# A change to a kernel

A Trainium2 kernel in raw Bass. Each change is traced through the code before it is run; then its result is given, and at the end why.

## The inputs

From the reference program:

~~~python
kernel_name = 'mk_conv_preact_d4_conv_nhwc768_r4_5d7ad4'
~~~

The reference program's inputs, by name, type and shape:

~~~text
x: float32 [8, 32, 32, 192]
L0_conv_w_qkv: float32 [192, 576]
L0_conv_b_qkv: float32 [576]
L0_conv_w_proj: float32 [192, 192]
L0_conv_b_proj: float32 [192]
L0_conv_rel_pos_h: float32 [63, 16]
L0_conv_rel_pos_w: float32 [63, 16]
L1_conv_registers: float32 [16, 192]
L1_conv_qkv_w: float32 [576, 192]
L1_conv_qkv_b: float32 [576]
L1_conv_out_w: float32 [192, 192]
L1_conv_out_b: float32 [192]
L2_conv_qkv_w: float32 [576, 192]
L2_conv_qkv_b: float32 [576]
L2_conv_proj_w: float32 [192, 192]
L2_conv_proj_b: float32 [192]
L2_conv_rel_pos_h: float32 [63, 16]
L2_conv_rel_pos_w: float32 [63, 16]
L3_conv_sin: float32 [32, 32, 16]
L3_conv_cos: float32 [32, 32, 16]
L3_conv_mask: float32 [12, 1024, 1024]
L3_conv_wq: float32 [192, 192]
L3_conv_bq: float32 [192]
L3_conv_wk: float32 [192, 192]
L3_conv_bk: float32 [192]
L3_conv_wv: float32 [192, 192]
L3_conv_bv: float32 [192]
L3_conv_lepe_w: float32 [5, 5, 1, 192]
L3_conv_lepe_b: float32 [192]
L3_conv_wo: float32 [192, 192]
L3_conv_bo: float32 [192]
~~~

## The kernel

This version passes the check below. Parts that the changes do not touch are left out, as marked.

~~~python
from contextlib import ExitStack
import numpy as np
import concourse.bass as bass
from concourse import mybir
# ... lines 5 to 11 stand in the diff
DIM = CHANNELS // HEADS
GROUPS = 3
G = HEADS // GROUPS
HALF = CHANNELS // 2
CHUNKS = TOKENS // P
TILES = CHUNKS * G
Q = 32
BANK = 512
# ... lines 20 to 28 left out
def alone(eng):
    eng.nop(nofuse=True)
def need(eng, sem, value, solo=False):
    if isinstance(value, int) and value <= 0:
        return
    eng.wait_ge(sem, value)
    if solo:
        alone(eng)
# ... lines 37 to 44 left out
def normalise_block(nc, sems, name, x_in, xn_out, stream_out, bias, gavg, lepe=None):
    with ExitStack() as ctx:
        def sb(n, shape):
            return ctx.enter_context(nc.sbuf_tensor(f"{name}_{n}", shape, F32))
        def sem(n):
            return sems.enter_context(nc.semaphore(f"{name}_{n}"))
        X2 = sb("x", [HALF, 2, 2, TOKENS])
        XN2 = sb("xn", [HALF, 2, 2, TOKENS])
        ST2 = sb("stream", [HALF, 2, 2, TOKENS])
# ... lines 54 to 75 left out
        if lepe:
            VP = sb("vpad", [HALF, 2, PAD, PAD])
            CV = sb("conv", [HALF, 2, TOKENS])
            wv_sb = sb("wv", [HALF, 2, CHANNELS])
            bv_sb = sb("bv", [HALF, 2])
# ... lines 81 to 95 left out
        def _(sp):
# ... lines 97 to 125 left out
        def _(eng):
            if lepe:
                nc.vector.memset(VP[:], 0.0).then_inc(pad_set, 1)
            def image(b, slot, last):
                X, XN, ST = X2[:, slot], XN2[:, slot], ST2[:, slot]
# ... lines 131 to 180 left out
        def _(pe):
            pe.wait_ge(loaded_c, 16 * consts)
            def image(b, slot, last):
                XN = XN2[:, slot]
# ... lines 185 to 207 left out
        def _(act):
# ... lines 209 to 211 left out
            def image(b, slot, last):
                X, ST = X2[:, slot], ST2[:, slot]
# ... lines 214 to 232 left out
def attend_block(nc, sems, name, kind, xn, stream, w, ident):
    rel, window, rotary = kind == "rel", kind == "window", kind == "rotary"
    KTOK = TOKENS + (P if window else 0)
    VC = KTOK // P
    KEYS = KEYS_W if window else TOKENS
    SLOTS = 4 if window else 2
    PROBS = 2 if rotary else 4
    PTSLOTS = 5 if rotary else 8
    UNITS = GROUPS * IMAGES
    YS = 1 if rotary else 2
    LAG = 0 if rotary else 1
    WIDTHS = [BANK, BANK] + ([P] if window else [])
    PIECES = len(WIDTHS)
    STARTS = [BANK * i for i in range(PIECES)]
    with ExitStack() as ctx:
        def sb(n, shape, dt=F32):
            return ctx.enter_context(nc.sbuf_tensor(f"{name}_{n}", shape, dt))
        def sem(n):
            return sems.enter_context(nc.semaphore(f"{name}_{n}"))
        S = ctx.enter_context(nc.psum_tensor(f"{name}_S", [P, SLOTS, KEYS], F32))
# ... lines 253 to 255 left out
        ident_sb = sb("ident", [P, P])
        wo_sb = sb("wo", [P, CHANNELS])
        wv_sb = sb("wv", [HALF, 2, G * DIM])
        bv_sb = sb("bv", [G * DIM, 1])
        XTOK = BANK if rotary else KTOK
        X = sb("X", [HALF, 2, XTOK])
        PTS = sb("PTS", [P, PTSLOTS, KEYS])
        OSB = sb("OSB", [P, BANK])
        Y = sb("Y", [HALF, YS, BANK])
        VT = OSB[0:G * DIM, :] if rotary else sb("VT", [G * DIM, BANK])[:]
        V = sb("V", [P, 2, VC, G, DIM])
# ... lines 267 to 269 left out
        inverse = sb("inverse", [P, TILES // 2])
# ... lines 271 to 275 left out
            QC = sb("QC", [DIM, G, TOKENS])
# ... lines 277 to 279 left out
            tab_w = sb("tab_w", [DIM, 2 * SIDE - 1])
        else:
            QQ = sb("QQ", [DIM * len(PAIRS), G, TOKENS], BF16)
        whole = sb("whole", [P, BANK])
        inverse_wide = (whole if rotary else sb("inverse_wide", [P, BANK]))[:].rearrange("p (t x) -> p t x", x=Q)
# ... lines 285 to 308 left out
        consts_loaded = sem("consts_loaded")
        loaded = sem("loaded")
# ... lines 311 to 313 left out
        moved = sem("moved") if rel else None
        rel_moved = sem("rel_moved") if rel else None
        REL_MOVES = 8
        split = sem("split")
# ... lines 318 to 328 left out
        s_ready = sem("s_ready")
        max_done = sem("max_done")
        exp_done = sem("exp_done")
        turned = sem("turned")
        evac_dve, evac_act = sem("evac_dve"), sem("evac_act")
        pv_done = sem("pv_done")
        o_out = sem("o_out")
        wo_loaded = sem("wo_loaded")
        y_stored = [sem(f"y_stored{s}") for s in range(YS)]
# ... lines 338 to 340 left out
        LOADS = NW + (3 if rotary else 1)
# ... lines 342 to 355 left out
        jobs = []
        def job(step, pe, dve=(), act=()):
            jobs.append((step, pe, list(dve), list(act)))
        def project(w_sb, rows, half):
            def run(n, par):
                cols = slice(STARTS[half], STARTS[half] + WIDTHS[half])
                if rotary:
                    cols = slice(0, BANK)
                    if half == 1:
                        nc.tensor.wait_ge(loaded_more, 16 * 3 * (n + 1))
                        alone(nc.tensor)
                for k in range(2):
                    last = nc.tensor.matmul(M[0:rows, 0:cols.stop - cols.start], w_sb[:, k, :], X[:, k, cols],
                                            start=k == 0, stop=k == 1)
                return last
            return run
# ... lines 372 to 381 left out
            def place(par):
                return nc.scalar.copy(V[:, par, 4 * half:4 * half + blocks, :, :],
                                      M[:, 0:64 * blocks].rearrange("p (j h d) -> p j h d", h=G, d=DIM))
# ... lines 385 to 401 left out
                    lambda par: nc.vector.tensor_scalar(whole[:], M[:], weights["bqk"][:, 0:1], None, ALU.add)])
# ... lines 403 to 596 left out
            def unit(hg, b):
                n = hg * IMAGES + b + 2
                store_outputs(hg, b, 0)
                if rel:
                    split_pieces(n)
                    store_outputs(hg, b, 1)
                    split_relative(n)
                else:
                    store_outputs(hg, b, 1)
                    split_pieces(n)
# ... lines 607 to 760 left out
        def _(eng):
# ... lines 762 to 794 left out
            def row_max(u, t):
# ... lines 796 to 803 left out
                if window:
                    add = mask_sb[:, 0 if c == 0 else 2 if c == CHUNKS - 1 else 1, :]
                else:
                    add = mask_sb[:, g, c, :]
# ... lines 808 to 860 left out
        def _(act):
# ... lines 862 to 867 left out
            def tail(n, half, which):
# ... lines 869 to 874 left out
            def exponential(u, t):
                T = TILES * u + t
# ... lines 877 to 879 left out
                src = S[:, t % SLOTS, :] if rel else PROB[:, t % PROBS, :]
                nc.scalar.activation(PROB[:, t % PROBS, :], src, ACT.Exp, bias=nmax[:, t % 4:t % 4 + 1],
                                     scale=1.0 if rel else -1.0, accum_out=sums[:, t:t + 1]).then_inc(exp_done, 1)
            def evacuate(u, par, t):
# ... lines 884 to 886 left out
                act.wait_ge(turned, TURNS * (TILES * u + t + 1))
# ... lines 888 to 890 left out
                nc.scalar.copy(PTS[:, pts_slot(par, t), k0:k0 + BANK], PT[:, 1, :]).then_inc(evac_act, 1)
            def outputs(u, half):
                act.wait_ge(pv_done, CHUNKS * u + 4 * half + 4)
                nc.scalar.copy(OSB[:], O[:]).then_inc(o_out, 1)
# ... lines 895 to 913 left out
            def epilogue():
                n = UNITS - 1
                outputs(n, 1)
                tail(n, 1, 1)
                tail(n, 1, 2)
            pairs(act, prologue, body, epilogue)
# ... lines 920 to 943 stand in the diff
    def base(u, k):
        started = tally([n for n, _ in START], k)
        if isinstance(u, int) and u == 0:
# ... lines 947 to 950 left out
    def upto(u, n, k):
        mine = used(u)
        return base(u, k) + tally(mine[:mine.index(n) + 1], k)
    def begun(n, v, k):
        return tally([m for m, _ in START[:START.index((n, v)) + 1]], k)
# ... lines 956 to 996 stand in the diff
        rows_moved = [sem(f"rows{h}_moved") for h in range(2)]
        nm_moved = sem("nm_moved")
        t_ready = sem("t_ready")
        t_dve, t_act = sem("t_dve"), sem("t_act")
        s_ready, s_done = sem("s_ready"), sem("s_done")
        nm_ready = sem("nm_ready")
# ... lines 1003 to 1015 stand in the diff
                for b in range(first):
                    body(hg, b, b % 2)
                with eng.Fori(first // 2, IMAGES // 2) as p:
                    for par in range(2):
                        body(hg, 2 * p + par, par)
        block = ctx.enter_context(nc.Block())
        @block.sync
# ... lines 1023 to 1091 stand in the diff
                    alone(sp)
                    rows(v, 1 - par, 0)
                    if not early:
                        sp.wait_ge(t_ready, upto(u, ("st", STEPS - 1, 1, 1), "pe"))
                        alone(sp)
                    keys(v, 1 - par)
                    rows(v, 1 - par, 1)
# ... lines 1099 to 1166 stand in the diff
            prologue()
            body(0, 0)
            body(1, 1)
# ... lines 1170 to 1182 left out
        def _(pe):
            def free(u, *names):
                latest = {}
                for n in names:
# ... lines 1187 to 1195 left out
                    for k in ("act", "dve") if started else (kind(ORDER[i]),):
                        at = -1 if started else i - (0 if v is u else len(ORDER))
                        if k not in latest or at > latest[k][0]:
                            latest[k] = at, base(0, k) if started else upto(v, ORDER[i], k)
                waits = {k: value for k, (_, value) in latest.items()}
                for k, value in waits.items():
                    pe.wait_ge(out_of[k], value)
            def transposed(u, par, s, pr):
# ... lines 1204 to 1252 stand in the diff
                alone(pe)
                for a in range(8):
                    for half in range(2):
                        x = 8 * r + a
                        at = 64 * half
# ... lines 1258 to 1263 left out
                                             QC[:, :, SIDE * i:SIDE * i + SIDE], start=True, stop=True)
                last.then_inc(t_ready, 1)
            def turn_max(u, qh, to):
# ... lines 1267 to 1287 stand in the diff
                        pe.wait_ge(t_dve, ready)
                        pe.wait_ge(wo_loaded, 16 * (u + 1))
                    alone(pe)
                    last = nc.tensor.matmul(T[0:HALF, to], wo_sb[:, m * HALF:(m + 1) * HALF], OSB[:], start=True, stop=True)
                last.then_inc(t_ready, 1)
            def job(u, par, n):
                if n not in used(u):
                    return
# ... lines 1296 to 1304 stand in the diff
                    turn_max(u, 1, to)
                elif n == "nm0":
                    turn_max(u + 1, 0, to)
                else:
                    half = int(n[-2] if n[:2] == "wo" else n[-1])
                    which = "wo" + n[-1] if n[:2] == "wo" else n[:3]
                    tail(u - half, half, which, to, upto(u, f"inv{half}", "dve") if which == "wo0" else None)
# ... lines 1312 to 1320 stand in the diff
                    if n == "nm0":
                        for m in range(8):
                            for pr in range(2):
# ... lines 1324 to 1332 stand in the diff
                    for pr in range(2):
                        straight(0, 0, m, pr)
            def body(u, par):
                for s in range(STEPS):
                    w_, wpar, m = maxed(u, par, s)
# ... lines 1338 to 1353 left out
        def _(eng):
            def row_max(w_, m, pr):
                c, kh = divmod(m, 2)
                qh, c = divmod(c, 4)
                eng.wait_ge(s_ready, 64 * w_ + 4 * m + 2 * pr + 2)
                nc.vector.tensor_reduce(nmp[:, qh, c, 2 * pr:2 * pr + 2, kh], S[:, pr], AX.X, ALU.max).then_inc(s_done, 1)
# ... lines 1360 to 1382 stand in the diff
                ins.then_inc(t_dve, 1)
            def prologue():
                nc.vector.memset(factor[0:64], 1.0)
# ... lines 1386 to 1393 stand in the diff
                    if n == "nm0":
                        for m in range(8):
# ... lines 1396 to 1412 stand in the diff
                    if not (is_last(u) and s >= STEPS - AHEAD):
                        for pr in range(2):
# ... lines 1415 to 1423 stand in the diff
            def exponential(u, s, pr, sd):
                act.wait_ge(t_ready, upto(u, ("st", s, pr, sd), "pe"))
                if pr == 0 and sd == 0:
                    need(act, pv_done, STEPS * u + s - PRING + 1, solo=True)
                nc.scalar.activation(PROB[:, s % PRING, 2 * pr + sd], T[:, slot(("st", s, pr, sd))], ACT.Exp
                                     ).then_inc(t_act, 1)
            def outputs(u, half):
                act.wait_ge(pv_done, STEPS * u + CHUNKS * (half + 1))
                if half:
                    act.wait_ge(t_ready, upto(u, "wo01", "pe"))
                elif not isinstance(u, int) or u:
                    act.wait_ge(t_ready, upto(u, "wo11", "pe"))
                alone(act)
                nc.scalar.copy(OSB[:], O[:]).then_inc(o_out, 1)
# ... lines 1438 to 1447 stand in the diff
                    ins = nc.scalar.copy(Y[:, m], T[0:HALF, to])
# ... lines 1449 to 1459 stand in the diff
                    for pr in range(2):
                        for sd in range(2):
# ... lines 1462 to 1471 left out
def program(nc, a, out):
    def scratch(n):
        return nc.dram_tensor(n, (IMAGES, HALF, 2, TOKENS), F32).ap()
    xn = scratch("xn_scratch")
# ... lines 1476 to 1478 left out
    for i, kind in enumerate(("rel", "window", "rel", "rotary")):
# ... lines 1480 to 1482 left out
        normalise_block(nc, sems, f"n{i}", x, xn, streams[i], w["bo"], a["gavg"], lepe)
        if kind == "rel":
            attend_rel(nc, sems, f"a{i}", xn, streams[i], w, a["ident"])
        else:
            attend_block(nc, sems, f"a{i}", kind, xn, streams[i], w, a["ident"])
# ... lines 1488 to 1499 left out
def _layouts(inp):
# ... lines 1501 to 1512 left out
    for i in range(4):
        if i == 3:
            (wq, wk, wv), (bq, bk, bv) = qkv[3], bias[3]
        else:
            wq, wk, wv = (qkv[i][:, n * CHANNELS:(n + 1) * CHANNELS] for n in range(3))
            bq, bk, bv = (bias[i][n * CHANNELS:(n + 1) * CHANNELS] for n in range(3))
# ... lines 1519 to 1524 left out
        if i in (0, 2):
# ... lines 1526 to 1528 left out
            rw = inp[f"L{i}_conv_rel_pos_w"][::-1].T
            a[p + "tab_h"] = rh
# ... lines 1531 to 1539 stand in the diff
                    a[p + "w" + n] = np.concatenate([_by_group(turned(wq)), _by_group(turned(wk))], axis=-1)
                    a[p + "b" + n] = np.concatenate([by(turned(bq)), by(turned(bk))], axis=-1)[:, :, None]
# ... lines 1542 to 1576 left out
~~~

## The check

Each version is built for the chip and then run in the instruction-level simulator with its race detector on. The run must end, and the outputs must be finite and agree with the reference within bounds. A version can fail by a data race, a semaphore race, a deadlock, NaN or inf, wrong values, a read of memory that it has not written, or a refusal by the build. The simulator fills memory that was never written with NaN and refuses most reads of bytes that still belong to an earlier tile. The race detector takes semaphore waits and drains, with what follows from them, as order. Queue order serves between TensorE's matmuls and transposes, except in the row-tile case below; on another engine it does not order a compute instruction's write after an earlier compute instruction's read, whatever the distance. It also counts as data races, when nothing orders them, two engines on one PSUM bank and 32-partition quadrant, reads included; two matmuls from different row tiles of one tiling mode into one bank and quadrant; and two Pool instructions in which different Q7 cores both read or both write the same 16 partitions, the cores being counted from each operand's start partition. A wait on an engine's compute instruction covers its earlier compute instructions. Most reads of SBUF or PSUM bytes last written under another tensor's name are refused, padding included.

## Change 1, to the kernel above

~~~diff
--- before.py
+++ after.py
@@ -5,7 +5,7 @@
 ALU = mybir.AluOpType
 ACT = mybir.ActivationFunctionType
 AX = mybir.AxisListType
-F32, BF16 = mybir.dt.float32, mybir.dt.bfloat16
+F32, F32R, BF16 = mybir.dt.float32, mybir.dt.float32r, mybir.dt.bfloat16
 P = 128
 IMAGES, SIDE, CHANNELS, HEADS = 8, 32, 192, 12
 TOKENS = SIDE * SIDE
@@ -920,24 +920,28 @@
 def attend_rel(nc, sems, name, xn, stream, w, ident):
     UNITS = GROUPS * IMAGES
     STEPS = 2 * CHUNKS
-    RING, PRING = 3, 4
+    RING, PRING = 3, 2
+    VARIANTS = 4
+    EIGHT = SIDE // VARIANTS
+    SPLITS = 4
     AHEAD = 12
-    JOBS = {1: ("sel1", "qk0"), 2: ("inv1", "qk1"), 3: ("v",), 4: ("nm1", "wo10"), 5: ("wo11",), 6: ("rel0",),
-            8: ("rel1",), 9: ("sel0", "rel2"), 10: ("rel3",), 11: ("inv0",), 12: ("nm0", "wo00"), 13: ("wo01",)}
+    JOBS = {1: ("sel1", "qk0"), 2: ("inv1", "qk1"), 3: ("v",), 4: ("nm1",), 5: ("rel0",), 6: ("wo10",), 7: ("rel1", "wo11"),
+            9: ("sel0", "rel2"), 11: ("rel3", "inv0"), 12: ("nm0",), 13: ("wo00",), 14: ("wo01",)}
     ORDER = [n for s in range(STEPS) for n in
              [("st", s, pr, sd) for pr in range(2) for sd in range(2)] + list(JOBS.get(s, ()))]
     AT = {n: i for i, n in enumerate(ORDER)}
     BY_DVE = ("sel0", "sel1", "inv0", "inv1", "qk0", "qk1", "v")
+    BY_BOTH = ("nm0", "nm1", "rel0", "rel1", "rel2", "rel3")
     TAIL1 = {"sel1", "inv1", "wo10", "wo11"}
-    MADE = {"qk0", "qk1", "rel0", "rel1", "rel2", "rel3"}
-    SKIP = {0: TAIL1, UNITS - 2: MADE, UNITS - 1: MADE | {"v", "nm0"}, UNITS: set(ORDER) - TAIL1}
-    START = [("qk0", 0), ("qk1", 0)] + [(f"rel{r}", 0) for r in range(4)] + [("qk0", 1), ("qk1", 1), ("v", 0)] + [
-        (f"rel{r}", 1) for r in range(4)] + [("nm0", 0)]
+    MADE = {"qk0", "qk1", "v", "rel0", "rel1", "rel2", "rel3"}
+    SKIP = {0: TAIL1, UNITS - 2: MADE, UNITS - 1: MADE | {"nm0"}, UNITS: set(ORDER) - TAIL1}
+    START = [(n, v) for v in range(2) for n in ("qk0", "qk1", "v", "rel0", "rel1", "rel2", "rel3")] + [("nm0", 0)]
+    assert len(START) % RING == 0
     assert len(ORDER) % RING == 0
     def kind(n):
-        return "dve" if n in BY_DVE else "act"
+        return "dve" if n in BY_DVE + BY_BOTH else "act"
     def tally(names, k):
-        return sum(k in ("pe", kind(n)) for n in names)
+        return sum(k == "pe" or k == kind(n) or (k == "act" and n in BY_BOTH) for n in names)
     def used(u):
         skip = SKIP.get(u, ()) if isinstance(u, int) else ()
         return [n for n in ORDER if n not in skip]
@@ -956,41 +960,48 @@
     def slot(n):
         return AT[n] % RING
     with ExitStack() as ctx:
-        def sb(n, shape):
-            return ctx.enter_context(nc.sbuf_tensor(f"{name}_{n}", shape, F32))
+        def sb(n, shape, dt=F32):
+            return ctx.enter_context(nc.sbuf_tensor(f"{name}_{n}", shape, dt))
         def sem(n):
             return sems.enter_context(nc.semaphore(f"{name}_{n}"))
+        def plain(ap):
+            return ap.bitcast(F32)
         S = ctx.enter_context(nc.psum_tensor(f"{name}_S", [P, 2, 2, BANK], F32))
         T = ctx.enter_context(nc.psum_tensor(f"{name}_T", [P, RING, BANK], F32))
         O = ctx.enter_context(nc.psum_tensor(f"{name}_O", [P, BANK], F32))
-        QX = sb("QX", [P, 2, 2, 2, TOKENS])
-        KX = sb("KX", [P, 2, 2, TOKENS])
+        QV = sb("QV", [P, 2, 2, VARIANTS, TOKENS], F32R)
+        QW = sb("QW", [P, 2, 2, TOKENS], F32R)
+        KV = sb("KV", [P, 2, 2, TOKENS], F32R)
+        KW = sb("KW", [P, TOKENS], F32R)
         PROB = sb("PROB", [P, PRING, G, BANK])
         V = sb("V", [P, 2, CHUNKS, G, 2 * DIM])
-        X = sb("X", [HALF, 2, 2, TOKENS])
-        whole = sb("whole", [P, 2, TOKENS])
+        X = sb("X", [HALF, 2, TOKENS])
+        VS = sb("VS", [P, CHUNKS, G, DIM])
+        whole = sb("whole", [P, TOKENS])
+        part = [sb(f"part{i}", [P, TOKENS], F32R) for i in range(2)]
         QC = sb("QC", [DIM, G, TOKENS])
-        RL = sb("RL", [P, 4, BANK])
-        RF = sb("RF", [P, G, BANK])
+        RL = [sb(f"RL{i}", [P, 2, BANK], F32R) for i in range(2)]
+        RF = [sb(f"RF{i}", [P, G, BANK], F32R) for i in range(2)]
         OSB = sb("OSB", [P, BANK])
         Y = sb("Y", [HALF, 2, BANK])
         nmp = sb("nmp", [P, 2, 4, G, 2])
         nm = sb("nm", [P, 2, 4, G])
-        MR = sb("MR", [G, 2, BANK])
+        MR = [sb(f"MR{i}", [G, BANK], F32R) for i in range(2)]
         inverse = sb("inverse", [P, 4 * G])
         inverse_wide = sb("inverse_wide", [P, BANK])
         ident_sb = sb("ident", [P, P])
         tab_h = sb("tab_h", [DIM, 2 * SIDE - 1])
-        tab_w = sb("tab_w", [DIM, SIDE, SIDE])
+        tab_w = QC[:, 0].rearrange("p (x c) -> p x c", c=SIDE)
         tab_d = sb("tab_d", [DIM, SIDE, SIDE])
         factor = sb("factor", [P, 1])
-        wqk_sb = sb("wqk", [HALF, 2, 2, P])
-        bqk_sb = sb("bqk", [P, 2, 1])
-        wv_sb = sb("wv", [HALF, 2, 2, G * DIM])
-        bv_sb = sb("bv", [P, 2, G * DIM])
+        wqk_sb = sb("wqk", [HALF, 2, P])
+        bqk_sb = sb("bqk", [P, 1])
+        wv_sb = sb("wv", [HALF, 2, G * DIM])
+        bv_sb = sb("bv", [P, G * DIM])
         wo_sb = sb("wo", [P, CHANNELS])
         consts_loaded = sem("consts_loaded")
         set_up = sem("set_up")
+        ones_placed = sem("ones_placed")
         loaded = sem("loaded")
         qc_moved = sem("qc_moved")
         k_moved = sem("k_moved")
@@ -1003,13 +1014,17 @@
         pv_done = sem("pv_done")
         o_out = sem("o_out")
         permuted = sem("permuted")
+        split = sem("split")
+        v_placed = sem("v_placed")
         widened = sem("widened")
         wo_loaded = sem("wo_loaded")
         y_stored = [sem(f"y{s}_stored") for s in range(2)]
         out_of = {"act": t_act, "dve": t_dve}
-        LOADS, ROWS = 16 * 5, 16 * 12
+        LOADS, ROWS = 16 * 5, 16 * 32
+        KEY_ROWS, MAX_ROWS = 16 * 12, 16 * 8
+        MOVES = 8 * 4
         CONSTS = 16 * 5
-        SETUP = 3
+        SETUP = 5
         def images(eng, body):
             for hg in range(GROUPS):
                 first = 4 if hg == 0 else 0
@@ -1023,69 +1038,75 @@
         def _(sp):
             sp.dma_start(ident_sb[:], ident).then_inc(consts_loaded, 16)
             sp.dma_start(tab_h[:], w["tab_h"]).then_inc(consts_loaded, 16)
-            sp.dma_start(tab_w[:], w["tab_w"]).then_inc(consts_loaded, 16)
+            sp.dma_start(tab_w, w["tab_w"]).then_inc(consts_loaded, 16)
+            sp.dma_start(QC[:, 1], w["ones_h"]).then_inc(consts_loaded, 16)
+            sp.dma_start(whole[:], w["ones_w"]).then_inc(consts_loaded, 16)
+            sp.wait_ge(set_up, SETUP)
+            alone(sp)
             for sd in range(2):
-                sp.dma_start(KX[64 * sd:64 * sd + 64].rearrange("p a b t -> p (a b) t"),
-                             w["ones"].unsqueeze(1).to_broadcast([64, 4, TOKENS])).then_inc(consts_loaded, 16)
-            def load(hg, b, par):
-                sp.dma_start(X[:, par], xn[b]).then_inc(loaded, 16)
-                sp.dma_start(wqk_sb[:, par], w["wqk"][hg]).then_inc(loaded, 16)
-                sp.dma_start(bqk_sb[:, par], w["bqk"][hg]).then_inc(loaded, 16)
-                sp.dma_start(wv_sb[:, par], w["wv"][hg]).then_inc(loaded, 16)
-                sp.dma_start(bv_sb[:, par], w["bvb"][hg]).then_inc(loaded, 16)
+                sp.dma_start(plain(KV[64 * sd + 48:64 * sd + 64]).rearrange("p a b t -> p (a b) t"),
+                             plain(part[0][0:DIM]).unsqueeze(1).to_broadcast([DIM, 4, TOKENS])).then_inc(ones_placed, 16)
+            def load(hg, b):
+                sp.dma_start(X[:], xn[b]).then_inc(loaded, 16)
+                sp.dma_start(wqk_sb[:], w["wqk"][hg]).then_inc(loaded, 16)
+                sp.dma_start(bqk_sb[:], w["bqk"][hg]).then_inc(loaded, 16)
+                sp.dma_start(wv_sb[:], w["wv"][hg]).then_inc(loaded, 16)
+                sp.dma_start(bv_sb[:], w["bvb"][hg]).then_inc(loaded, 16)
             def lines(v, par, ready):
                 sp.wait_ge(t_dve, ready)
                 alone(sp)
                 for g in range(G):
-                    sp.dma_start(QC[:, g], whole[DIM * g:DIM * g + DIM, par]).then_inc(qc_moved, 16)
+                    sp.dma_start(QC[:, g], whole[DIM * g:DIM * g + DIM]).then_inc(qc_moved, 16)
             def maxima(u, par, qh, ready):
-                sp.wait_ge(t_act, ready)
+                sp.wait_ge(t_dve, ready)
                 alone(sp)
+                cols = slice(qh * BANK, (qh + 1) * BANK)
                 for g in range(G):
-                    row, cols = 64 * (g % 2) + 63, slice(qh * BANK, (qh + 1) * BANK)
-                    sp.dma_start(QX[row:row + 1, par, g // 2, :, cols],
-                                 MR[g:g + 1, qh].unsqueeze(1).to_broadcast([1, 2, BANK])).then_inc(nm_moved, 16)
+                    for i in range(2):
+                        row = 64 * (g % 2) + 32 * i + 31
+                        sp.dma_start(plain(QW[row:row + 1, par, g // 2, cols]), plain(MR[i][g:g + 1])
+                                     ).then_inc(nm_moved, 16)
             def rows(v, par, half):
                 cols = slice(half * BANK, (half + 1) * BANK)
+                done = rows_moved[half]
+                for g in range(G):
+                    to = QV[64 * (g % 2):64 * (g % 2) + 64, par, g // 2, :, cols]
+                    for j, i in enumerate((0, 1, 0)):
+                        sp.dma_start(plain(to[DIM * j:DIM * j + DIM]), plain(part[i][DIM * g:DIM * g + DIM, cols]).unsqueeze(
+                            1).to_broadcast([DIM, VARIANTS, BANK])).then_inc(done, 16)
                 for sd in range(2):
-                    for j in range(2):
-                        sp.dma_start(QX[64 * sd:64 * sd + 16, par, :, j, cols],
-                                     RF[64 * half + 16 * j:64 * half + 16 * j + 16, sd:G:2]).then_inc(rows_moved[half], 16)
-                    for pr in range(2):
-                        sp.dma_start(QX[64 * sd + 32:64 * sd + 64, par, pr, :, cols],
-                                     RF[64 * half + 32:64 * half + 64, 2 * pr + sd].unsqueeze(1).to_broadcast([32, 2, BANK])
-                                     ).then_inc(rows_moved[half], 16)
-                    for pr in range(2):
-                        g = 2 * pr + sd
-                        sp.dma_start(QX[64 * sd + 16:64 * sd + 32, par, pr, :, cols],
-                                     whole[DIM * g:DIM * g + DIM, par, cols].unsqueeze(1).to_broadcast([DIM, 2, BANK])
-                                     ).then_inc(rows_moved[half], 16)
+                    for i in range(2):
+                        for j in range(VARIANTS):
+                            at, of = 64 * sd + 48 + EIGHT * i, 64 * half + EIGHT * j
+                            sp.dma_start(plain(QV[at:at + EIGHT, par, :, j, cols]),
+                                         plain(RF[i][of:of + EIGHT, sd:G:2])).then_inc(done, 16)
+                        at, of = 64 * sd + Q * i, 64 * half + Q
+                        sp.dma_start(plain(QW[at:at + Q, par, :, cols]), plain(RF[i][of:of + Q, sd:G:2])).then_inc(done, 16)
             def keys(v, par):
                 for g in range(G):
-                    at = 64 * (g % 2) + 16
-                    sp.dma_start(KX[at:at + DIM, par, g // 2], whole[64 + DIM * g:64 + DIM * g + DIM, par]
-                                 ).then_inc(k_moved, 16)
+                    for j, i in enumerate((0, 0, 1)):
+                        at, of = 64 * (g % 2) + DIM * j, 64 + DIM * g
+                        sp.dma_start(plain(KV[at:at + DIM, par, g // 2]), plain(part[i][of:of + DIM])).then_inc(k_moved, 16)
             def section(n, par, bring):
                 v, u = n - 1, n - 3
                 fixed = isinstance(n, int)
                 made, early, turned = not fixed or n <= UNITS, fixed and n <= 2, not fixed or 2 < n < UNITS + 2
                 if made:
                     lines(v, 1 - par, begun("qk1", v, "dve") if early else upto(u, "qk1", "dve"))
-                if not early:
-                    maxima(u, 1 - par, 1, upto(u, "nm1", "act"))
                 if bring:
-                    if early:
-                        need(sp, t_dve, begun("v", 0, "dve") if n == 2 else 0)
-                    else:
-                        sp.wait_ge(t_dve, upto(u, "v", "dve"))
+                    sp.wait_ge(t_dve, begun("v", v, "dve") if early else upto(u, "v", "dve"))
                     alone(sp)
                     bring()
+                if not early:
+                    maxima(u, 1 - par, 1, upto(u, "nm1", "dve"))
                 if early and n == 2:
-                    maxima(0, 0, 0, begun("nm0", 0, "act"))
+                    maxima(0, 0, 0, begun("nm0", 0, "dve"))
                 elif turned:
-                    maxima(n - 2, par, 0, upto(u, "nm0", "act"))
+                    maxima(n - 2, par, 0, upto(u, "nm0", "dve"))
                 if made:
-                    sp.wait_ge(permuted, 16 * (v + 1))
+                    sp.wait_ge(permuted, MOVES * (v + 1))
+                    alone(sp)
+                    sp.wait_ge(split, SPLITS * (v + 1))
                     alone(sp)
                     if not early:
                         sp.wait_ge(t_ready, upto(u, ("st", CHUNKS - 1, 1, 1), "pe"))
@@ -1099,68 +1120,103 @@
             def image(hg, b, par):
                 n = hg * IMAGES + b
                 if isinstance(n, int) and n == 0:
-                    load(0, 0, 0)
+                    load(0, 0)
                 else:
-                    section(n, par, lambda: load(hg, b, par))
+                    section(n, par, lambda: load(hg, b))
             images(sp, image)
             for n in range(UNITS, UNITS + 3):
                 section(n, n % 2, None)
         @block.gpsimd
         def _(pool):
+            def separate(v, half, ready):
+                cols = slice(half * BANK, (half + 1) * BANK)
+                pool.wait_ge(t_dve, ready)
+                if half == 0:
+                    for moved, rows in ((rows_moved[0], ROWS), (rows_moved[1], ROWS), (k_moved, KEY_ROWS)):
+                        need(pool, moved, rows * v)
+                alone(pool)
+                nc.gpsimd.tensor_copy(part[0][:, cols], whole[:, cols]).then_inc(split, 1)
+                pool.wait_ge(split, SPLITS * v + 2 * half + 1)
+                alone(pool)
+                nc.gpsimd.tensor_tensor(part[1][:, cols], whole[:, cols], plain(part[0][:, cols]), ALU.subtract
+                                        ).then_inc(split, 1)
             def permute(v, r, ready, wide=0):
-                pool.wait_ge(t_act, ready)
+                pool.wait_ge(t_dve, ready)
                 if r == 0:
                     for half in range(2):
                         need(pool, rows_moved[half], ROWS * v)
+                    pool.wait_ge(split, SPLITS * (v + 1))
                 need(pool, widened, wide)
                 alone(pool)
-                for quad in range(4):
-                    lines = slice(32 * quad, 32 * quad + 32)
-                    if quad % 2 == 0:
-                        src = RL[lines, r].rearrange("p (i g x) -> p i g x", g=G, x=SIDE)
-                        dst = RF[lines].rearrange("p g (i x) -> p i g x", x=SIDE)[:, 4 * r:4 * r + 4]
-                    else:
-                        src = RL[lines, r].rearrange("p (x g y) -> p x g y", g=G, y=16)
-                        dst = RF[lines].rearrange("p g (y x) -> p x g y", x=SIDE)[:, 8 * r:8 * r + 8]
-                    nc.gpsimd.tensor_copy(dst, src).then_inc(permuted, 1)
+                for i in range(2):
+                    for quad in range(4):
+                        lines = slice(32 * quad, 32 * quad + 32)
+                        if quad % 2 == 0:
+                            src = RL[i][lines, r % 2].rearrange("p (i g x) -> p i g x", g=G, x=SIDE)
+                            dst = RF[i][lines].rearrange("p g (i x) -> p i g x", x=SIDE)[:, 4 * r:4 * r + 4]
+                        else:
+                            src = RL[i][lines, r % 2].rearrange("p (x g y) -> p x g y", g=G, y=16)
+                            dst = RF[i][lines].rearrange("p g (y x) -> p x g y", x=SIDE)[:, 8 * r:8 * r + 8]
+                        nc.gpsimd.tensor_copy(dst, src).then_inc(permuted, 1)
             def widen(ready, moves):
                 pool.wait_ge(t_dve, ready)
                 pool.wait_ge(permuted, moves)
                 alone(pool)
                 nc.gpsimd.tensor_copy(inverse_wide[:].rearrange("p (t x) -> p t x", x=Q),
                                       inverse[:].unsqueeze(2).to_broadcast([P, 4 * G, Q])).then_inc(widened, 1)
-            def store(b, half, ready):
-                for m in range(2):
-                    pool.wait_ge(t_act, ready[m])
-                    alone(pool)
-                    pool.dma_start(stream[b][:, m, half * BANK:(half + 1) * BANK], Y[:, m],
-                                   accum_op=ALU.add).then_inc(y_stored[m], 16)
-            def unit(hg, b, more):
+            def store(b, half, m, ready):
+                pool.wait_ge(t_act, ready)
+                alone(pool)
+                pool.dma_start(stream[b][:, m, half * BANK:(half + 1) * BANK], Y[:, m],
+                               accum_op=ALU.add).then_inc(y_stored[m], 16)
+            def place(v, par):
+                need(pool, permuted, MOVES * (v + 1) if not isinstance(v, int) or v else 0)
+                pool.wait_ge(t_dve, begun("v", v, "dve") if isinstance(v, int) and v < 2 else upto(v - 2, "v", "dve"))
+                need(pool, pv_done, STEPS * (v - 1))
+                alone(pool)
+                nc.gpsimd.tensor_copy(V[:, par, :, :, 0:DIM], VS[:]).then_inc(v_placed, 1)
+            def unit(hg, b, par, before, more, follows):
                 u = hg * IMAGES + b
-                need(pool, t_ready, upto(u, "wo11", "pe") if not isinstance(u, int) or u else 0, solo=True)
+                if follows:
+                    place(u + 1, 1 - par)
+                if before is not None:
+                    widen(upto(u, "sel1", "dve"), MOVES * (u + 2) if more else MOVES * UNITS)
+                if more:
+                    for half in range(2):
+                        separate(u + 2, half, upto(u, f"qk{half}", "dve"))
+                    permute(u + 2, 0, upto(u, "rel0", "dve"), 2 * u)
+                if before is not None:
+                    for m in range(2):
+                        store(before, 1, m, upto(u, f"wo1{m}", "act"))
                 pool.dma_start(wo_sb[:], w["wo"][hg]).then_inc(wo_loaded, 16)
                 if more:
-                    for r in range(2):
-                        permute(u + 2, r, upto(u, f"rel{r}", "act"), 2 * u)
-                widen(upto(u, "sel0", "dve"), 16 * (u + 2) + 8 if more else 16 * UNITS)
+                    permute(u + 2, 1, upto(u, "rel1", "dve"), 2 * u)
+                widen(upto(u, "sel0", "dve"), MOVES * (u + 2) + MOVES // 2 if more else MOVES * UNITS)
                 if more:
                     for r in range(2, 4):
-                        permute(u + 2, r, upto(u, f"rel{r}", "act"), 2 * u + 1)
-                store(b, 0, [upto(u, f"wo0{m}", "act") for m in range(2)])
-                widen(upto(u + 1, "sel1", "dve"), 16 * (u + 3) if more else 16 * UNITS)
-                store(b, 1, [upto(u + 1, f"wo1{m}", "act") for m in range(2)])
+                        permute(u + 2, r, upto(u, f"rel{r}", "dve"), 2 * u + 1)
+                for m in range(2):
+                    store(b, 0, m, upto(u, f"wo0{m}", "act"))
+            pool.wait_ge(ones_placed, 32)
+            place(0, 0)
             for v in range(2):
+                for half in range(2):
+                    separate(v, half, begun(f"qk{half}", v, "dve"))
                 for r in range(4):
-                    permute(v, r, begun(f"rel{r}", v, "act"))
+                    permute(v, r, begun(f"rel{r}", v, "dve"))
             for hg in range(GROUPS):
                 last = hg == GROUPS - 1
-                if hg == 0:
-                    unit(0, 0, True)
-                with pool.Fori(int(hg == 0), IMAGES - 2 if last else IMAGES) as b:
-                    unit(hg, b, True)
+                unit(hg, 0, 0, IMAGES - 1 if hg else None, True, True)
+                unit(hg, 1, 1, 0, True, True)
+                with pool.Fori(1, IMAGES // 2 - 1 if last else IMAGES // 2) as p:
+                    for par in range(2):
+                        unit(hg, 2 * p + par, par, 2 * p + par - 1, True, True)
                 if last:
                     for b in range(IMAGES - 2, IMAGES):
-                        unit(hg, b, False)
+                        unit(hg, b, b % 2, b - 1, False, b < IMAGES - 1)
+            widen(upto(UNITS, "sel1", "dve"), MOVES * UNITS)
+            for m in range(2):
+                store(IMAGES - 1, 1, m, upto(UNITS, f"wo1{m}", "act"))
             for done in y_stored:
                 pool.wait_ge(done, 16 * 2 * UNITS)
         def bodies(eng, prologue, body, epilogue):
@@ -1204,49 +1260,62 @@
                 qh, kc = divmod(s, CHUNKS)
                 free(u, ("st", s, pr, 0), ("st", s, pr, 1))
                 if pr == 0 and kc == 0:
-                    pe.wait_ge(nm_moved, 64 * (2 * u + qh + 1))
+                    pe.wait_ge(nm_moved, MAX_ROWS * (2 * u + qh + 1))
                 alone(pe)
+                cols, keys = slice(qh * BANK, (qh + 1) * BANK), slice(P * kc, P * kc + P)
                 for sd in range(2):
                     lines = slice(64 * sd, 64 * sd + 64)
-                    nc.tensor.matmul(T[:, slot(("st", s, pr, sd))], KX[lines, par, pr, P * kc:P * kc + P],
-                                     QX[lines, par, pr, kc // 4, qh * BANK:(qh + 1) * BANK],
-                                     start=True, stop=True).then_inc(t_ready, 1)
+                    nc.tensor.matmul(T[:, slot(("st", s, pr, sd))], KW[lines, keys], QW[lines, par, pr, cols],
+                                     start=True, stop=False)
+                for sd in range(2):
+                    lines = slice(64 * sd, 64 * sd + 64)
+                    nc.tensor.matmul(T[:, slot(("st", s, pr, sd))], KV[lines, par, pr, keys],
+                                     QV[lines, par, pr, kc // 2, cols], start=False, stop=True).then_inc(t_ready, 1)
             def straight(w_, par, m, pr):
                 c, kh = divmod(m, 2)
                 need(pe, s_done, 32 * w_ + 2 * m + pr - 1)
                 if pr == 0 and m == 0:
-                    pe.wait_ge(k_moved, 64 * (w_ + 1))
+                    pe.wait_ge(k_moved, KEY_ROWS * (w_ + 1))
                 if pr == 0 and m % 8 == 0:
                     pe.wait_ge(rows_moved[m // 8], ROWS * (w_ + 1))
                 alone(pe)
+                queries = slice(P * c, P * c + P)
                 for sd in range(2):
                     lines = slice(64 * sd, 64 * sd + 64)
-                    nc.tensor.matmul(S[:, pr, sd], QX[lines, par, pr, kh, P * c:P * c + P],
-                                     KX[lines, par, pr, kh * BANK:(kh + 1) * BANK],
-                                     start=True, stop=True).then_inc(s_ready, 1)
+                    nc.tensor.matmul(S[:, pr, sd], QW[lines, par, pr, queries], KW[lines, kh * BANK:(kh + 1) * BANK],
+                                     start=True, stop=False)
+                for kq in range(2):
+                    here, keys = slice(256 * kq, 256 * kq + 256), slice(BANK * kh + 256 * kq, BANK * kh + 256 * kq + 256)
+                    for sd in range(2):
+                        lines = slice(64 * sd, 64 * sd + 64)
+                        last = nc.tensor.matmul(S[:, pr, sd, here], QV[lines, par, pr, 2 * kh + kq, queries],
+                                                KV[lines, par, pr, keys], start=False, stop=kq == 1)
+                        if kq:
+                            last.then_inc(s_ready, 1)
             def values(u, par, s):
                 qh, kc = divmod(s, CHUNKS)
                 pe.wait_ge(t_act, upto(u, ("st", s, 1, 1), "act"))
                 if kc == 0:
                     need(pe, o_out, 2 * u + qh)
+                    pe.wait_ge(v_placed, u + 1)
                 alone(pe)
                 for g in range(G):
                     last = nc.tensor.matmul(O[Q * g:Q * g + Q], V[:, par, kc, g], PROB[:, s % PRING, g],
                                             start=kc == 0, stop=kc == CHUNKS - 1)
                 last.then_inc(pv_done, 1)
-            def project(v, par, half, to):
+            def project(v, half, to):
                 pe.wait_ge(loaded, LOADS * (v + 1))
                 alone(pe)
                 for k in range(2):
-                    last = nc.tensor.matmul(T[:, to], wqk_sb[:, par, k], X[:, par, k, half * BANK:(half + 1) * BANK],
+                    last = nc.tensor.matmul(T[:, to], wqk_sb[:, k], X[:, k, half * BANK:(half + 1) * BANK],
                                             start=k == 0, stop=k == 1)
                 last.then_inc(t_ready, 1)
-            def project_v(par, to):
+            def project_v(to):
                 alone(pe)
                 for kc in range(CHUNKS):
                     for k in range(2):
-                        last = nc.tensor.matmul(T[:, to, 64 * kc:64 * kc + 64], X[:, par, k, P * kc:P * kc + P],
-                                                wv_sb[:, par, k], start=k == 0, stop=k == 1)
+                        last = nc.tensor.matmul(T[:, to, 64 * kc:64 * kc + 64], X[:, k, P * kc:P * kc + P],
+                                                wv_sb[:, k], start=k == 0, stop=k == 1)
                 last.then_inc(t_ready, 1)
             def relative(v, r, to):
                 pe.wait_ge(qc_moved, 64 * (v + 1))
@@ -1267,21 +1336,19 @@
                 pe.wait_ge(nm_ready, 2 * u + qh + 1)
                 alone(pe)
                 for c in range(4):
-                    last = nc.tensor.matmul(T[0:G, to, P * c:P * c + P], nm[:, qh, c], ident_sb[:], start=True, stop=True)
+                    last = nc.tensor.transpose(T[0:G, to, P * c:P * c + P], nm[:, qh, c], ident_sb[:])
                 last.then_inc(t_ready, 1)
             def tail(u, half, which, to, ready):
                 if which == "sel":
                     pe.wait_ge(o_out, 2 * u + half + 1)
                     alone(pe)
                     for c in range(4):
-                        last = nc.tensor.matmul(T[:, to, G * c:G * c + G], OSB[:, P * c:P * c + P],
-                                                ident_sb[:, DIM:P:Q], start=True, stop=True)
+                        last = nc.tensor.transpose(T[:, to, P * c:P * c + P], OSB[:, P * c:P * c + P], ident_sb[:])
                 elif which == "inv":
                     pe.wait_ge(widened, 2 * u + half + 1)
                     alone(pe)
                     for c in range(4):
-                        last = nc.tensor.matmul(T[:, to, P * c:P * c + P], inverse_wide[:, P * c:P * c + P], ident_sb[:],
-                                                start=True, stop=True)
+                        last = nc.tensor.transpose(T[:, to, P * c:P * c + P], inverse_wide[:, P * c:P * c + P], ident_sb[:])
                 else:
                     m = int(which[2])
                     if m == 0:
@@ -1296,9 +1363,9 @@
                 free(u, n)
                 to = slot(n)
                 if n[:2] == "qk":
-                    project(u + 2, par, int(n[2]), to)
+                    project(u + 2, int(n[2]), to)
                 elif n == "v":
-                    project_v(1 - par, to)
+                    project_v(to)
                 elif n[:3] == "rel":
                     relative(u + 2, int(n[3]), to)
                 elif n == "nm1":
@@ -1312,9 +1379,10 @@
             def prologue():
                 pe.wait_ge(consts_loaded, CONSTS)
                 pe.wait_ge(set_up, SETUP)
+                pe.wait_ge(ones_placed, 32)
                 alone(pe)
                 for i, (n, v) in enumerate(START):
-                    to = (i + 1) % RING
+                    to = i % RING
                     if i >= RING:
                         back = START[i - RING]
                         pe.wait_ge(out_of[kind(back[0])], begun(*back, kind(back[0])))
@@ -1324,9 +1392,9 @@
                                 straight(0, 0, m, pr)
                         turn_max(0, 0, to)
                     elif n == "v":
-                        project_v(0, to)
+                        project_v(to)
                     elif n[:2] == "qk":
-                        project(v, v, int(n[2]), to)
+                        project(v, int(n[2]), to)
                     else:
                         relative(v, int(n[3]), to)
                 for m in range(8, AHEAD):
@@ -1360,23 +1428,33 @@
             def combine(w_, qh):
                 eng.wait_ge(s_done, 32 * w_ + 16 * (qh + 1))
                 nc.vector.tensor_reduce(nm[:, qh], nmp[:, qh], AX.X, ALU.max, negate=True).then_inc(nm_ready, 1)
-            def take(n, to, ready, v, par, tail):
-                eng.wait_ge(t_ready, ready)
+            def take(n, to, ready, v, tail, turned):
+                if n in BY_BOTH:
+                    eng.wait_ge(t_act, turned)
+                else:
+                    eng.wait_ge(t_ready, ready)
                 if n[:2] == "qk":
                     half = int(n[2])
+                    need(eng, qc_moved, 64 * v)
+                    need(eng, split, SPLITS * v)
                     alone(eng)
-                    ins = nc.vector.tensor_scalar(whole[:, par, half * BANK:(half + 1) * BANK], T[:, to],
-                                                  bqk_sb[:, par, 0:1], factor[:, 0:1], ALU.add, ALU.mult)
+                    ins = nc.vector.tensor_scalar(whole[:, half * BANK:(half + 1) * BANK], T[:, to],
+                                                  bqk_sb[:, 0:1], factor[:, 0:1], ALU.add, ALU.mult)
+                elif n[:3] == "rel":
+                    r = int(n[3])
+                    ins = nc.vector.tensor_tensor(RL[1][:, r % 2], T[:, to], plain(RL[0][:, r % 2]), ALU.subtract)
+                elif n[:2] == "nm":
+                    ins = nc.vector.tensor_tensor(MR[1][:], T[0:G, to], plain(MR[0][:]), ALU.subtract)
                 elif n == "v":
-                    need(eng, pv_done, STEPS * (v - 1))
+                    need(eng, v_placed, v)
                     alone(eng)
                     ins = nc.vector.tensor_tensor(
-                        V[:, par, :, :, 0:DIM], T[:, to].rearrange("p (c g d) -> p c g d", g=G, d=DIM),
-                        bv_sb[:, par].rearrange("p (g d) -> p g d", d=DIM).unsqueeze(1).to_broadcast([P, CHUNKS, G, DIM]),
+                        VS[:], T[:, to].rearrange("p (c g d) -> p c g d", g=G, d=DIM),
+                        bv_sb[:].rearrange("p (g d) -> p g d", d=DIM).unsqueeze(1).to_broadcast([P, CHUNKS, G, DIM]),
                         ALU.add)
                 elif n[:3] == "sel":
                     need(eng, widened, tail, solo=True)
-                    ins = nc.vector.reciprocal(inverse[:], T[:, to, 0:4 * G])
+                    ins = nc.vector.reciprocal(inverse[:], T[:, to, DIM:BANK:Q])
                 else:
                     alone(eng)
                     ins = nc.vector.tensor_tensor(OSB[:], T[:, to], OSB[:], ALU.mult)
@@ -1386,8 +1464,10 @@
                 nc.vector.memset(factor[64:P], SCALE).then_inc(set_up, 1)
                 nc.vector.memset(V[:, :, :, :, DIM:2 * DIM], 1.0).then_inc(set_up, 1)
                 eng.wait_ge(consts_loaded, CONSTS)
-                nc.vector.tensor_tensor(tab_d[:], tab_w[:], tab_w[:, :, SIDE - 1:SIDE].to_broadcast([DIM, SIDE, SIDE]),
+                nc.vector.tensor_tensor(tab_d[:], tab_w, tab_w[:, :, SIDE - 1:SIDE].to_broadcast([DIM, SIDE, SIDE]),
                                         ALU.subtract).then_inc(set_up, 1)
+                nc.vector.tensor_copy(part[0][0:DIM], QC[:, 1]).then_inc(set_up, 1)
+                nc.vector.tensor_copy(KW[:], whole[:]).then_inc(set_up, 1)
                 eng.wait_ge(set_up, SETUP)
                 alone(eng)
                 for i, (n, v) in enumerate(START):
@@ -1396,17 +1476,15 @@
                             for pr in range(2):
                                 row_max(0, m, pr)
                         combine(0, 0)
-                    elif kind(n) == "dve":
-                        take(n, (i + 1) % RING, begun(n, v, "pe"), v, v, 0)
+                    take(n, i % RING, begun(n, v, "pe"), v, 0, begun(n, v, "act"))
                 for m in range(8, AHEAD):
                     for pr in range(2):
                         row_max(0, m, pr)
-            def jobs(u, par, names):
+            def jobs(u, names):
                 for n in names:
                     if n in used(u) and kind(n) == "dve":
                         tail = 2 * u + (0 if n[-1] == "0" else -1)
-                        v, vpar = (u + 1, 1 - par) if n == "v" else (u + 2, par)
-                        take(n, slot(n), upto(u, n, "pe"), v, vpar, tail)
+                        take(n, slot(n), upto(u, n, "pe"), u + 2, tail, upto(u, n, "act"))
             def body(u, par):
                 for s in range(STEPS):
                     w_, _, m = maxed(u, par, s)
@@ -1415,9 +1493,9 @@
                             row_max(w_, m, pr)
                         if m % 8 == 7:
                             combine(w_, m // 8)
-                    jobs(u, par, JOBS.get(s, ()))
+                    jobs(u, JOBS.get(s, ()))
             def epilogue():
-                jobs(UNITS, 0, ("sel1", "inv1"))
+                jobs(UNITS, ("sel1", "inv1"))
             bodies(eng, prologue, body, epilogue)
         @block.scalar
         def _(act):
@@ -1438,10 +1516,11 @@
             def take(n, to, ready, v, stores):
                 act.wait_ge(t_ready, ready)
                 if n[:3] == "rel":
-                    need(act, permuted, 16 * v, solo=True)
-                    ins = nc.scalar.copy(RL[:, int(n[3])], T[:, to])
+                    r = int(n[3])
+                    need(act, permuted, MOVES * v + 8 * (r - 1), solo=True)
+                    ins = nc.scalar.copy(RL[0][:, r % 2], T[:, to])
                 elif n[:2] == "nm":
-                    ins = nc.scalar.copy(MR[:, int(n[2])], T[0:G, to])
+                    ins = nc.scalar.copy(MR[0][:], T[0:G, to])
                 else:
                     m = int(n[3])
                     need(act, y_stored[m], 16 * stores, solo=True)
@@ -1449,11 +1528,11 @@
                 ins.then_inc(t_act, 1)
             def prologue():
                 for i, (n, v) in enumerate(START):
-                    if kind(n) == "act":
-                        take(n, (i + 1) % RING, begun(n, v, "pe"), v, 0)
+                    if n not in BY_DVE:
+                        take(n, i % RING, begun(n, v, "pe"), v, 0)
             def jobs(u, names):
                 for n in names:
-                    if n in used(u) and kind(n) == "act":
+                    if n in used(u) and n not in BY_DVE:
                         take(n, slot(n), upto(u, n, "pe"), u + 2, 2 * u - (n[:3] == "wo1"))
             def body(u, par):
                 for s in range(STEPS):
@@ -1531,9 +1610,10 @@
             a[p + "tab_w"] = np.stack([rw[:, SIDE - 1 - x:2 * SIDE - 1 - x] for x in range(SIDE)], axis=1)
             a[p + "bvb"] = np.broadcast_to(by(bv)[:, None, :], (GROUPS, P, G * DIM))
             key, line = np.arange(TOKENS)[None, :], np.arange(Q)[:, None]
-            a[p + "ones"] = np.concatenate([(key // SIDE % DIM == line[0:DIM]).astype(f), np.zeros((DIM, TOKENS), f),
-                                            (key % SIDE == line).astype(f)])
-            a[p + "ones"][63] = 1.0
+            a[p + "ones_h"] = np.tile((key // SIDE % 8 == line[0:8]).astype(f), (2, 1))
+            by_col = (key % SIDE == line).astype(f)
+            by_col[Q - 1] = 1.0
+            a[p + "ones_w"] = np.tile(by_col, (4, 1))
         else:
             for n, turned in (("qk", lambda t: t), ("qkr", _turn_pairs)):
                 if n == "qk" or i == 3:
~~~

### Trace

**Step 1: the hunks.**
- Header: adds `F32R`.
- `attend_rel` constants: `PRING` goes 4 to 2, with new `VARIANTS`, `EIGHT`, `SPLITS`. `JOBS` moves wo10, wo11, rel0, rel1, rel3, wo00 and wo01. `BY_BOTH` jobs are counted on both t_act and t_dve. `START` has 15 entries, and v is now made two units ahead.
- Buffers: QX and KX become QV, QW, KV, KW in F32R. X, whole, weights and MR lose slots. `part`, VS and second copies of RL, RF and MR are added. `tab_w` is a view of QC.
- Counts: `ones_placed`, `split`, `v_placed`, ROWS 512, KEY_ROWS 192, MAX_ROWS 128, MOVES 32, SETUP 5.
- SP: constants are staged through QC and whole. Rows and keys come from `part` and RF. Maxima are sent after the load.
- Pool: `separate`, doubled `permute`, `place`, and units reordered.
- PE: split accumulation, real transposes, `v_placed`.
- DVE: second takes. ACT: copies of RL[0] and MR[0].
- Layouts: `ones_h` and `ones_w`.

**Step 2: does SBUF still fit?** Bytes per partition:
- QV 65536, QW 16384, KV 16384, KW 4096: 102400.
- PROB 16384, V 8192, X 8192, VS 2048, whole 4096, part 8192: 149504.
- QC 16384, RL 8192, RF 16384, OSB 2048, Y 4096: 196608.
- nmp and nm 384, MR 4096, inverse 64, inverse_wide 2048, ident 512, tab_h 252, tab_d 4096, factor 4: 208064.
- wqk 1024, bqk 4, wv 512, bv 256, wo 768: 210628.

The Trainium skill's SBUF page leaves about 208 KiB. The margin is about 2,200 bytes, and rounding the few small tensors up costs far less. PSUM is S 4, T 3 and O 1 banks: eight.

**Step 3: ring slots.** The job counts are 2+2+1+1+1+1+2+2+2+1+1+1 = 17, and 64+17 = 81 divides by 3. START's 15 uses end on slot 2, so the body starts on slot 0 as `AT` gives. A `BY_BOTH` bank is read by ACT, then by DVE after `eng.wait_ge(t_act, turned)`. It is freed on t_dve, so the two engines never meet in one bank.

**Step 4: the constants.** Five DMAs match CONSTS. `set_up` gets factor, V, tab_d, part and KW: 5. Could part[0] be overwritten while SP still broadcasts it? Pool begins with `pool.wait_ge(ones_placed, 32)`. `whole` is rewritten only after DVE waits `set_up` for 5, and QC only after a later t_dve. The stationary operand of `relative` lies in left-out lines; the printed preparation makes `tab_d` a separate tensor.

**Step 5: DMA counts and coverage.** `rows`: 4 groups x 3 = 12, plus 2 x 2 x (4+1) = 20, gives 32 DMAs. `keys`: 12. `maxima`: 8. QV lines 0-47 come from parts 0,1,0 and lines 48-63 from RF high and low. KV has parts 0,0,1, then the ones. QW takes 32 high and 32 low lines. Every operand line is filled. Both sides of each such DMA are `plain`, so no DMA casts.

**Step 6: values.** The products are q0k0 + q1k0 + q0k1; only the low-by-low term is dropped. Variant `kc // 2` covers 256 keys, which is eight lines and matches `key // SIDE % 8`. In `straight`, `2 * kh + kq` picks the same variant. Line 31 of KW is all ones. During the max pass it meets tab_d's last column, which is w minus w, zero; afterwards it meets the maximum in two pieces.

**Step 7: PSUM groups.** Within one call of `transposed`, sd 0 and sd 1 use different T banks, so its two row tiles do not share one. `start=True` on 512 columns clears and sets the bits, and the later matmuls add. In `straight`, columns 0-255 end with `stop=False`. The PSUM page says last_mm has no observable effect, and both s_ready increments follow the final pieces: 64 per unit, as `row_max` expects.

**Step 8: single MR.** `nc.scalar.copy(MR[0][:], ...)` has no nm_moved wait. Is the previous maximum still being sent? At s=4, nm1 follows PE's wait at s=0 for 128*(2u+1). At s=12, nm0 follows the wait at s=8 for 128*(2u+2). PE's t_ready carries that to ACT, and DVE follows ACT.

**Step 9: RL.** For r=2, ACT waits 32v+8, which is r=0's eight copies. For r=3 it waits 32v+16. For r=0 it waits 32v-8, the previous r=2; v=0 skips. RL[1] inherits this through t_act.

**Step 10: whole and part.** DVE qk waits qc_moved 64v and split 4v, which are all the readers of `whole` after the set-up. `separate` waits rows_moved 512v on both halves and k_moved 192v. Its subtraction waits the copy's own split. SP's `rows` and `keys` read `part` only after split 4(v+1).

**Step 11: Pool core rule.** Quadrant copies use cores 0 and 1 on lines 32-63, where full-width ones use 2 and 3. Full to quadrant: r=0 waits split 4(v+1), covering the earlier `place` and `widen`; r=2 waits widened 2u+1. Quadrant to full: `widen` waits 32(u+2)+16, and `place` waits 32(v+1). `separate(1, 0)` in the prologue waits rows_moved 512, whose DMAs SP issues after permuted 32. Each switch is ordered.

**Step 12: V.** DVE writes VS after v_placed v. `place(v)` waits v's t_dve and pv_done 16(v-1). PE waits v_placed u+1. Unit 22 places 23; unit 23 has `follows` false. The total is 24.

**Step 13: cycles in the waits.**
- Prologue: Pool place(0) needs only v of 0. separate(0) and permute(0) then release SP's rows(0), and those release separate(1). DVE's qk0 of 1 needs qc_moved 64 and split 4, both available.
- Middle, u=5: PE inv1 needs widened 10. Pool needs place(6), with pv_done 80 from unit 4's values. rel0 needs qc_moved 512 from lines(7), released by qk1. inv0 needs widened 11, after r=0, the stores of wo1 at s 6-7, and r=1.
- End: the last `widen` makes 48, which epilogue inv1 awaits.

**Step 14: PRING 2.** exp(s) needs values(s-2). The place of `values` in PE's body and of `outputs` in ACT's body is left out, so no cycle can be shown there; ring order itself needs values(s-2) only before the second pair of s.

**Step 15: remaining uses.** X is reloaded after t_dve of v, which follows all its projections. wo_sb is reloaded after both wo1 stores' t_act waits. ACT's Y waits 2u and 2u-1 match the store order. The fp32 transposes have 128 input partitions and a matching output dtype; `DIM:BANK:Q` picks 16 sums.

**Step 16: forecast.** No fault was found. The riskiest accesses are the single MR, closed by `pe.wait_ge(nm_moved, MAX_ROWS * (2 * u + qh + 1))`, and the Pool quadrant switches, closed by `pool.wait_ge(split, SPLITS * (v + 1))`. The remaining doubt is how the builder takes F32R bytes moved through a bitcast, plus the unseen positions under PRING 2. A pass is expected.

Verdict before the run: it passes the check (chance of passing: 77 in 100).

### Result

The version passed the check. It also gave the right result on a Trainium2 chip.

## Why change 1 passed

A near version failed with a data race:

~~~text
RaceCondition: Serialization hazard (Pool instruction with Q7 core 2 reading SBUF partitions 32-47 then Pool instruction with Q7 core 0 reading SBUF partitions 32-47): the earlier instruction is Pool instruction #26 and engine Pool is only synchronized with Pool instructions through #24 when the current instruction issues; two Q7 cores both reading, or both writing, the same 16 SBUF partitions at the same time can corrupt data and hang the Pool engine (seen on trn2 hardware). Make the Pool engine wait for the earlier instruction's completion before it issues the current one.
Earlier instruction:
[cut]
~~~

From that version to this one:

~~~diff
--- before.py
+++ after.py
@@ -1146,4 +1146,5 @@
                     for half in range(2):
                         need(pool, rows_moved[half], ROWS * v)
+                    pool.wait_ge(split, SPLITS * (v + 1))
                 need(pool, widened, wide)
                 alone(pool)
@@ -1170,4 +1171,5 @@
                                accum_op=ALU.add).then_inc(y_stored[m], 16)
             def place(v, par):
+                need(pool, permuted, MOVES * (v + 1) if not isinstance(v, int) or v else 0)
                 pool.wait_ge(t_dve, begun("v", v, "dve") if isinstance(v, int) and v < 2 else upto(v - 2, "v", "dve"))
                 need(pool, pv_done, STEPS * (v - 1))
@@ -1197,9 +1199,8 @@
                     store(b, 0, m, upto(u, f"wo0{m}", "act"))
             pool.wait_ge(ones_placed, 32)
+            place(0, 0)
             for v in range(2):
                 for half in range(2):
                     separate(v, half, begun(f"qk{half}", v, "dve"))
-                if v == 0:
-                    place(0, 0)
                 for r in range(4):
                     permute(v, r, begun(f"rel{r}", v, "dve"))
~~~

The easiest break is Pool switching between full-width copies and quadrant copies. `separate` and `place` start at partition 0, so core 2 serves partitions 32-47. The `permute` copy of `quad` 1 starts at 32, so core 0 serves them.

The near version's message names that pairing, core 2 then core 0, both reading 32-47, with Pool synchronised only through #24 while the earlier instruction is #26. The earlier one is likely `place(0, 0)` or the last subtract of `separate`; the message does not name it. There `place(0, 0)` stood after `separate`, and `permute` had no wait on `split`.

Here `pool.wait_ge(split, SPLITS * (v + 1))` stands before r=0's copies. A wait on an engine's compute instruction covers its earlier compute instructions, and `place(0, 0)` now comes before `separate`, so one wait covers both. The opposite switch, into `place`, is held by `need(pool, permuted, MOVES * (v + 1) ...)` in `place`. In the units that is 32(u+2), which all copies through image u+1 reach.

The rule comes from the stated check and the message. The Trainium skill's GPSIMD page adds that consecutive Pool instructions are no barrier between the cores.

The trace in hindsight. The forecast was right. Step 11 decided it: the cores 0 and 1 against 2 and 3, split 4(v+1) covering `place`, widened 2u+1, and `place` waiting 32(v+1) all recount correctly. The sums of steps 2, 3, 5, 8, 9 and 13 recount too: 210628 bytes, 17 jobs, 32 row DMAs. The result settles the step 16 doubt over F32R bytes moved through a bitcast, and the step 14 doubt over `PRING` 2, whose order rested on left-out lines. Step 4 also left `relative`'s stationary operand unseen; the right values, in the simulator and on the chip, settle it.

To carry over. When Pool work mixes copies starting at partition 0 with copies starting at other quadrants, check at every switch where different Q7 cores both read or both write the same 16 partitions, in both directions, that the last earlier copy is covered by a semaphore wait or a drain, or by what follows from them, including a copy that has its own semaphore.
